# A change to a kernel

A Trainium2 kernel in raw Bass. Each change is traced through the code before it is run; then its result is given, and at the end why.

## The inputs

From the reference program:

~~~python
kernel_name = 'mk_adaln_d1_jaxref_r8_8e65b1'
~~~

The reference program's inputs, by name, type and shape:

~~~text
L0_attn_x: float32 [4, 1024, 128]
L0_attn_Wq: float32 [128, 128]
L0_attn_Wk: float32 [128, 128]
L0_attn_Wv: float32 [128, 128]
L0_attn_Wf: float32 [16, 128]
L0_attn_Wg1: float32 [8, 128]
L0_attn_Wg2: float32 [128, 8]
L0_attn_ln_w: float32 [128]
L0_attn_Wo: float32 [128, 128]
L0_ffn_router_w: float32 [8, 128]
L0_ffn_expert_bias: float32 [8]
L0_ffn_w1: float32 [8, 256, 128]
L0_ffn_w3: float32 [8, 256, 128]
L0_ffn_w2: float32 [8, 128, 256]
L0_ffn_sw1: float32 [2, 256, 128]
L0_ffn_sw3: float32 [2, 256, 128]
L0_ffn_sw2: float32 [2, 128, 256]
L0_c: float32 [4, 128]
L0_wmod: float32 [128, 768]
~~~

## The kernel

This version passes the check below. Parts that the changes do not touch are left out, as marked.

~~~python
from contextlib import ExitStack
import concourse.bass as bass
from concourse import mybir
ALU = mybir.AluOpType
ACT = mybir.ActivationFunctionType
AX = mybir.AxisListType
F32 = mybir.dt.float32
F32R = mybir.dt.float32r
I32 = mybir.dt.int32
U32 = mybir.dt.uint32
P = 128
TB = 512
NT = TB // P
RSQRT_SEED = 0x5F3759DF
def wait(eng, sem, value):
    if isinstance(value, int) and value <= 0:
        return
    eng.wait_ge(sem, value)
class Chain:
    def __init__(self, eng, sem, before):
        self.eng, self.sem, self.before, self.n = eng, sem, before, 0
    def __call__(self, ins):
        self.n += 1
        ins.then_inc(self.sem, 1)
        self.eng.wait_ge(self.sem, self.before + self.n)
def rsqrt(dve, link, y, x, t, s):
    link(dve.tensor_scalar(t.bitcast(I32), x.bitcast(I32), 1, None, ALU.logical_shift_right))
    link(dve.tensor_scalar(y.bitcast(I32), t.bitcast(I32), -1, RSQRT_SEED, ALU.mult, ALU.add))
    link(dve.tensor_tensor(t, x, y, ALU.mult))
    link(dve.scalar_tensor_tensor(t, t, -0.5, y, ALU.mult, ALU.mult))
    link(dve.scalar_tensor_tensor(y, t, 1.5, y, ALU.add, ALU.mult))
    root = 0.375 ** 0.5
    link(dve.scalar_tensor_tensor(t, x, root, y, ALU.mult, ALU.mult))
    link(dve.tensor_tensor(s, t, y, ALU.mult))
    link(dve.scalar_tensor_tensor(t, s, -1.25 / root, s, ALU.add, ALU.mult))
    link(dve.scalar_tensor_tensor(y, t, 1.875, y, ALU.add, ALU.mult))
RSQRT_STEPS = 9
U = 12
RING = 4
AHEAD, BEHIND = 2, 2
LOAD = 2
DIAG_LATE, KEEP = 4, 7
def build(nc, x, cmod, attw, wg12, w13T, w2T, bias, consts, ids, tiles, pads, H, out):
    B, N, D = x.shape
    HD = D // H
    NEXP = bias.shape[0]
    NFF = w13T.shape[1]
    NSH = NFF - NEXP
    HID = w13T.shape[2] // 2
    NB = B * N // TB
    BPB = N // TB
    NC = HID // P
    NF1 = NSH * NC
    NTOK = B * N
    REG = NTOK + P
    NTILE = tiles.shape[1] - NEXP
    TURNS = NTILE // U
    ROW = P + 1
    NQ = 2 * H
    assert NQ * HD // 2 == P
    assert D == P and NC == 2 and NEXP == 8 and NSH == 2 and HD == 8 and N % TB == 0
    assert NTILE % U == 0 and U % RING == 0 and NTILE >= 2 * NTOK // P + NEXP - 1 and TURNS >= 3
    h_dram = nc.dram_tensor("h_dram", [NEXP * REG + (NTILE - 2 * NTOK // P) * P, ROW], F32).ap()
    y_dram = nc.dram_tensor("y_dram", [2 * NTOK + pads.shape[0] * P, P], F32).ap()
    y_tiles = y_dram[0:2 * NTOK].rearrange("(n p) d -> p n d", p=P)
    x_tiles = x.rearrange("b (k t p) d -> (b k) p t d", t=NT, p=P)
    out_tiles = out.rearrange("b (k t p) d -> p (b k t) d", t=NT, p=P)
    with ExitStack() as ctx:
        def sb(name, shape, dt=F32):
            return ctx.enter_context(nc.sbuf_tensor(name, shape, dt))
        def sem(name):
            return ctx.enter_context(nc.semaphore(name))
        def parts(whole, *widths):
            ends = [sum(widths[:n + 1]) for n in range(len(widths))]
            return [whole[:, e - w:e] for e, w in zip(ends, widths)]
        consts_sb = sb("consts_sb", list(consts.shape))
        ident, head_ones, center, before, ones, mean_col, expert_no, keep, region = \
            parts(consts_sb, P, H, P, P, P, 1, NEXP, NB, NEXP)
        ids_sb = sb("ids_sb", [P, 2, NB * NT], I32)
        tiles_sb = sb("tiles_sb", [1, NTILE + NEXP])
        tile_no, one_row = tiles_sb[:, 0:NTILE], tiles_sb[:, NTILE:NTILE + NEXP]
        spread_v = sb("spread_v", [P, HD, P], F32R)
        gather_v = sb("gather_v", [P, 2, NQ])
# ... lines 84 to 124 left out
        NSQ = NT * H + 2 * NT
# ... lines 126 to 130 left out
        S = sb("S", [P, HD, TB])
# ... lines 132 to 146 left out
        dif = sb("dif", [P, NT])
        wt = sb("wt", [P, 2, NB * NT])
        tanh_d = sb("tanh_d", [P, NT])
        chosen = sb("chosen", [P, 2, NT, NEXP])
# ... lines 151 to 154 left out
        G = G.rearrange("p (c n) -> p c n", n=TB)
# ... lines 156 to 177 left out
        y_in = [w13_all, y_second]
        total = S
        diag = [a.rearrange("p (k t n) -> p k t n", t=NT, n=P) for a in
                (*parts(work, *[2 * TB] * 5), *parts(w2_gain[:, :, :, :].rearrange("p b c n -> p (b c n)"), *[2 * TB] * 2),
                 qT[:, :, :].rearrange("p a n -> p (a n)"))]
        ff = [ctx.enter_context(nc.psum_tensor(f"ff{n}", [P, TB], F32)) for n in range(4)]
        ybank = ctx.enter_context(nc.psum_tensor("ybank", [P, TB], F32))
        at = [ctx.enter_context(nc.psum_tensor(f"at{n}", [P, TB], F32)) for n in range(2)]
        obank = ctx.enter_context(nc.psum_tensor("obank", [P, TB], F32))
        abank, bbank = ff[2], ff[3]
        sum_banks = ff
# ... lines 189 to 247 left out
        s_tanh = sem("s_tanh")
        s_wt = sem("s_wt")
        s_early = sem("s_early")
        s_pos = sem("s_pos")
# ... lines 252 to 260 left out
        s_shared = sem("s_shared")
        s_xsh = sem("s_xsh")
        s_wog = sem("s_wog")
        s_woc = sem("s_woc")
# ... lines 265 to 267 left out
        s_scan = [sem(f"s_scan{n}") for n in range(2)]
        s_tab = sem("s_tab")
        s_prow = sem("s_prow")
        s_table = sem("s_table")
        s_pad = sem("s_pad")
        s_trow = [sem(f"s_trow{u}") for u in range(U)]
        s_yrow = [sem(f"s_yrow{u}") for u in range(U)]
        s_tr = sem("s_tr")
        s_th = sem("s_th")
        s_staged = sem("s_staged")
        s_tf1 = sem("s_tf1")
        s_tsilu = sem("s_tsilu")
        s_tG = sem("s_tG")
        s_tf2 = sem("s_tf2")
        s_ty = sem("s_ty")
        s_yin = [sem(f"s_yin{b}") for b in range(NB)]
        s_diag = sem("s_diag")
        s_diag_late = sem("s_diag_late")
        s_sum = sem("s_sum")
        s_fin = sem("s_fin")
        s_out3 = sem("s_out3")
        s_store = sem("s_store")
        TGT_STEPS = 3
        RT_STEPS = 5
        block = ctx.enter_context(nc.Block())
        def on(f, b, *a):
            if 0 <= b < NB:
                f(b, *a)
        def half(v):
            return v % 2
        def scans(b, v):
            return HD // 2 * b + v // 2 + 1
        def squares(b):
            return (x_sq_end, t_sq_end, mu_end) if b == NB - 1 else (x_sq, t_sq, mu)
        def token_rows(b):
            return h2_spare if b == NB - 2 else h2
        def hidden(b, n):
            return (G[:, n, :] if b < NB - 1 else (qT, decay)[n // NC][:, n % NC, :])
        def pair_of(b, n):
            return (abank, bbank) if b > NB - 3 and n % 2 == 0 else (ff[0], ff[1])
        def down_bank(b):
            return obank if b == NB - 2 else ff[0]
        def wait_scatter(eng, b):
            if b >= 0:
                eng.wait_ge(s_scatter[b % 2], 16 * 2 * NT * (b // 2 + 1))
        def projected(b, n):
            return abank if b else (abank, bbank, at[1], obank, bbank)[n]
        ORDER = (1, 3, 2, 4, 0)
        def turns(eng, body):
            for q in range(TURNS):
                body(q, q == 0, q == TURNS - 1)
        def step(f, q, u, off, first, last):
            turn, slot = divmod(u + off, U)
            if not (first and turn < 0) and not (last and turn > 0):
                f(q + turn if turn else q, slot)
        def expert_numbers(j, engine):
            return nc.values_load_multi_w_load_instructions(
                tile_expert[0:1, bass.ds(j, LOAD * U)], engines=(engine,), min_val=0, max_val=NEXP - 1,
                skip_runtime_bounds_check_because="the table holds minima with NEXP - 1")[1]
        @block.sync
        def _(sp):
            sp.dma_start(xall[:, 0:NT, :], x_tiles[0]).then_inc(ld["x0"], 16)
            sp.dma_start(cmod_sb[:, :], cmod).then_inc(ld["mod"], 16)
            sp.dma_start(wg_sb[:, :], wg12).then_inc(ld["attw"], 16)
            sp.dma_start(attw_sb[:, :], attw).then_inc(ld["attw"], 16)
            sp.dma_start(consts_sb[:, :], consts).then_inc(ld["consts"], 16)
            sp.dma_start(xall[:, NT:2 * NT, :], x_tiles[1]).then_inc(ld["x1"], 16)
            for b in range(2, NB):
                sp.dma_start(xall[:, b * NT:(b + 1) * NT, :], x_tiles[b]).then_inc(ld["xrest"], 16)
            sp.dma_start(bias_sb[:, :], bias.partition_broadcast(P)).then_inc(ld["table"], 16)
            sp.dma_start(ids_sb[:, :, :], ids).then_inc(ld["table"], 16)
            sp.dma_start(tiles_sb[:, :], tiles).then_inc(ld["table"], 16)
            sp.dma_start(w13, w13T[:, 0:NSH, :]).then_inc(ld["w13"], 16)
            sp.dma_start(w2_sb[:, :, :, :], w2T).then_inc(ld["w2"], 16)
            sp.dma_start(w13_all[:, :, :], w13T[:, NSH:, :]).then_inc(ld["w13_all"], 16)
            sp.dma_start(h_dram[NEXP * REG:, :].rearrange("(n p) w -> n p w", p=P),
                         pads[NEXP:, :, :]).then_inc(s_pad, 16)
            sp.wait_ge(s_prow, 1)
            pad_rows = nc.values_load_multi_w_load_instructions(
                pad_row[0:1, :], engines=(mybir.EngineType.SP,), min_val=0, max_val=(NEXP - 1) * REG + NTOK,
                skip_runtime_bounds_check_because="a region holds NTOK rows and a tile more")[1]
            for e in range(NEXP):
                sp.dma_start(h_dram[bass.ds(pad_rows[e], P), :], pads[e, :, :]).then_inc(s_pad, 16)
            sp.wait_ge(s_table, 1)
            sp.wait_ge(s_pad, 16 * (NEXP + 1))
            wait_scatter(sp, NB - 2)
            wait_scatter(sp, NB - 1)
            def body(q, first, last):
                for u in range(U):
                    r = sp.value_load(tile_row[0:1, bass.ds(q * U + u, 1)], min_val=0, max_val=h_dram.shape[0] - P)
                    wait(sp, s_yrow[u], 16 * q)
                    sp.dma_start(rows[:, u, :], h_dram[bass.ds(r, P), :]).then_inc(s_trow[u], 16)
            turns(sp, body)
            for u in range(U):
                sp.wait_ge(s_yrow[u], 16 * TURNS)
            for b in range(NB):
                for k in range(2):
                    sp.dma_start(y_in[k][:, b, :].rearrange("p (t n) -> p t n", n=P),
                                 y_tiles[:, (k * NB + b) * NT:(k * NB + b + 1) * NT, :]).then_inc(s_yin[b], 16)
            for b in range(NB):
                sp.wait_ge(s_out3, b + 1)
                sp.dma_start(out_tiles[:, b * NT:(b + 1) * NT, :], xall[:, b * NT:(b + 1) * NT, :]).then_inc(s_store, 16)
            sp.wait_ge(s_store, 16 * NB)
        LD = {"consts": 16, "mod": 16, "attw": 2 * 16, "x0": 16, "x1": 16, "xrest": (NB - 2) * 16, "w13": 16, "w13_all": 16, "w2": 16, "table": 3 * 16}
        @block.tensor
        def _(pe):
            def split3(dst, w_hi, w_lo, h_hi, h_lo):
                pe.matmul(dst, w_hi, h_hi, start=True, stop=False)
                pe.matmul(dst, w_hi, h_lo, start=False, stop=False)
                return pe.matmul(dst, w_lo, h_hi, start=False, stop=True)
            pe.wait_ge(ld["mod"], LD["mod"])
            pe.wait_ge(s_sc, 1)
            for n, j in enumerate((0, 1, 3, 4)):
                ins = pe.matmul(ff[0][:, n * B:(n + 1) * B], wmod_sb[:, j * P:(j + 1) * P], sc[:, :], start=True, stop=True)
            ins.then_inc(s_mod, 1)
            pe.wait_ge(ld["attw"], LD["attw"])
            pe.matmul(bbank[:, 0:P], wg1_sb[:, :], wg2_sb[:, :], start=True, stop=True).then_inc(s_mod, 1)
            def by_row(bank, j):
                pe.wait_ge(s_scw, 1)
                pe.wait_ge(s_ready, 1)
                for b in range(B):
                    ins = pe.matmul(bank[:, b * P:(b + 1) * P], sc_wide[:, b, :], wmod_sb[:, j * P:(j + 1) * P],
                                    start=True, stop=True)
                ins.then_inc(s_rows, 1)
            def transpose_x1(b):
                wait(pe, s_xn1, b + 1)
                wait(pe, s_khat, b)
                for t in range(NT):
                    ins = pe.transpose(abank[:, t * P:(t + 1) * P], xn1[:, t, :], ident[:, :])
                ins.then_inc(s_t1, 1)
            def project(b, n):
                if n == 0:
                    wait(pe, s_hT_hi, b + 1)
                    wait(pe, s_hT_lo, b + 1)
                elif b:
                    wait(pe, s_act, 5 * b + n)
                elif n == len(ORDER) - 1:
                    pe.wait_ge(s_act, 2)
                w = ORDER[n]
                split3(projected(b, n)[:, :], watt_hi[:, w, :], watt_lo[:, w, :], hT_hi[:, :], hT_lo[:, :]).then_inc(s_proj, 1)
            def k_norms(b):
                wait(pe, s_ksq, b + 1)
                wait(pe, s_rs, RSQRT_STEPS * b)
                wait(pe, s_tgt, TGT_STEPS * (b - 3))
                wait(pe, s_var2, b - 2)
                for t in range(NT):
                    ins = pe.matmul(x_sq[:, t * H:(t + 1) * H], ksq[:, t * P:(t + 1) * P], head_ones[:, :],
                                    start=True, stop=True)
                ins.then_inc(s_n2, 1)
            def transpose_rn(b):
                wait(pe, s_rnw, b + 1)
                wait(pe, s_act, 5 * b + 5 if b else 1)
                for t in range(NT):
                    ins = pe.transpose(abank[:, t * P:(t + 1) * P],
                                       rn_wide[:, t, :, :].rearrange("p h k -> p (h k)"), ident[:, :])
                ins.then_inc(s_rnT, 1)
            def spread(b, v):
                if v == 0:
                    wait(pe, s_v_hi, b + 1)
                    wait(pe, s_v_lo, b + 1)
                wait(pe, s_scan[half(v)], scans(b, v) - 1)
                pe.matmul(at[half(v)][:, :], spread_v[:, v, :], vT_hi[:, :], start=True, stop=False)
                pe.matmul(at[half(v)][:, :], spread_v[:, v, :], vT_lo[:, :], start=False, stop=True).then_inc(s_vb, 1)
            def gather(b, k):
                if k == 0:
                    wait(pe, s_og, b)
                    wait(pe, s_qS, (HD - 1) * b + HD // 2)
                    if b == 0:
                        pe.wait_ge(s_gather, 2)
                else:
                    wait(pe, s_qS, (HD - 1) * (b + 1))
                    wait(pe, s_q7, b + 1)
                for n in range(HD // 2):
                    v = k * HD // 2 + n
                    product = qS[:, v, :] if v < HD - 1 else khat[:, b % 2, :]
                    ins = pe.matmul(obank[n * NQ:(n + 1) * NQ, :], gather_v[:, k, :], product, start=(k == 0), stop=(k == 1),
                                    tile_position=(0, n * NQ))
                ins.then_inc(s_red, 1)
            def project_out(b, rows_out):
                bank = at[0] if b == NB - 1 else bbank
                wait(pe, s_og, b + 1)
                if b < NB - 1:
# ... lines 450 to 452 left out
                for t in range(NT):
                    ins = pe.matmul(bank[:, t * P:(t + 1) * P], og[:, t * P:(t + 1) * P], wo_c[:, b // BPB, :],
                                    start=True, stop=True)
                ins.then_inc(s_out, 1)
# ... lines 457 to 494 left out
            def transpose_back(b):
                bank = at[0] if b == NB - 1 else abank if b == NB - 2 else bbank
                wait(pe, s_h2T, b + 1)
                if b == NB - 2:
                    wait(pe, s_khat, NB)
                elif b == NB - 1:
                    wait(pe, s_x2, NB)
                for t in range(NT):
                    ins = pe.transpose(bank[:, t * P:(t + 1) * P], h2T[:, t * P:(t + 1) * P], ident[:, :])
                ins.then_inc(s_hb, 1)
# ... lines 505 to 533 left out
            def down(b):
                wait(pe, s_G, NF1 * (b + 1))
                if b == 0:
                    pe.wait_ge(s_w2g, B)
                for t in range(NT):
                    for n in range(NF1):
                        ins = pe.matmul(down_bank(b)[:, t * P:(t + 1) * P], hidden(b, n)[:, t * P:(t + 1) * P],
                                        w2_gain[:, b // BPB, n, :], start=(n == 0), stop=(n == NF1 - 1))
                ins.then_inc(s_f2, 1)
# ... lines 543 to 642 left out
            def rows_T(q, u):
                j = q * U + u
                wait(pe, s_trow[u], 16 * q + 16)
                wait(pe, s_th, j - 1)
                pe.transpose(at[u % 2][:, 0:P], rows[:, u, 0:P], ident[:, :]).then_inc(s_tr, 1)
            def first(q, u):
                j = q * U + u
                wait(pe, s_th, j + 1)
                wait(pe, s_staged, j + 1)
                wait(pe, s_tG, j - RING + 1)
                for c in range(2 * NC):
                    ins = pe.matmul(ff[u % RING][:, c * P:(c + 1) * P], stage[u % RING][:, c * P:(c + 1) * P], t_h[:, u % RING, :],
                                    start=True, stop=True)
                ins.then_inc(s_tf1, 1)
            def second(q, u):
# ... lines 658 to 660 left out
                e = experts[j % (LOAD * U)]
                bank = (ybank, obank)[u % 2]
                wait(pe, s_tG, j + 1)
                wait(pe, s_ty, j - 1)
                for c in range(NC):
                    ins = pe.matmul(bank[:, 0:P], t_G[:, u % RING, c * P:(c + 1) * P],
                                    w_2[:, bass.ds(e * HID + c * P, P)], start=(c == 0), stop=(c == NC - 1))
                ins.then_inc(s_tf2, 1)
            def body(q, start, end):
                for u in range(U):
                    first(q, u)
                    step(rows_T, q, u, AHEAD, start, end)
                    step(second, q, u, -BEHIND, start, end)
                if end:
                    for n in range(BEHIND):
                        second(q, U - BEHIND + n)
            for u in range(AHEAD):
                rows_T(0, u)
            turns(pe, body)
            for _ in range(KEEP):
                pe.matmul(at[0][:, :], ident[:, :], xall[:, 0:NT, :].rearrange("p t n -> p (t n)"), start=True, stop=True)
            for b in range(NB):
                if b < DIAG_LATE:
                    pe.wait_ge(s_diag, b + 1)
                else:
                    pe.wait_ge(s_diag_late, b - DIAG_LATE + 1)
                pe.wait_ge(s_yin[b], 32)
                wait(pe, s_fin, b - len(sum_banks) + 1)
                for t in range(NT):
                    for k in range(2):
                        ins = pe.matmul(sum_banks[b % len(sum_banks)][:, t * P:(t + 1) * P], diag[b][:, k, t, :],
                                        y_in[k][:, b, t * P:(t + 1) * P], start=(k == 0), stop=(k == 1))
                ins.then_inc(s_sum, 1)
        @block.scalar
        def _(act):
            act.wait_ge(ld["mod"], LD["mod"])
            act.activation(sc[:, :], c_sb[:, :], ACT.Silu).then_inc(s_sc, 1)
            def normalise_x1(b):
                wait(act, s_st1, min(b, 3) + 1)
                wait(act, s_t1, b)
                for t in range(NT):
                    col = b * NT + t
                    ins = act.activation(xn1[:, t, :], xall[:, col, :], ACT.Identity, bias=nmr1[:, col:col + 1],
                                         scale=rstd1[:, col:col + 1])
                ins.then_inc(s_xn1, 1)
            def modulate_1(b):
                wait(act, s_t1, b + 1)
                wait(act, s_hT_lo, b)
                act.activation(hT[:, :], abank[:, :], ACT.Identity, bias=shift1[:, b:b + 1], scale=scale1[:, b:b + 1]) \
                    .then_inc(s_hT, 1)
                wait(act, s_hT, b + 1)
                wait(act, s_proj, 5 * b)
                act.activation(hT_hi[:, :], hT[:, :], ACT.Copy).then_inc(s_hT_hi, 1)
            def activate(b, n, dst, func, scale=1.0):
                wait(act, s_proj, 5 * b + n + 1)
                act.activation(dst, projected(b, n)[:, :], func, scale=scale).then_inc(s_act, 1)
            def take_k(b):
                wait(act, s_khat, b)
                activate(b, 0, kT[:, :], ACT.Silu)
                wait(act, s_n2, b)
                wait(act, s_act, 5 * b + 1)
                act.activation(ksq[:, :], kT[:, :], ACT.Square).then_inc(s_ksq, 1)
            def take_decay(b):
                wait(act, s_scan[1], scans(b - 2, HD - 1))
                activate(b, 1, decay[:, b % 2, :], ACT.Tanh, 0.5)
            def finish_decay(b):
                wait(act, s_act, 5 * b + 2)
                act.activation(decay[:, b % 2, :], decay[:, b % 2, :], ACT.Copy, bias=0.5, scale=0.5).then_inc(s_decay, 1)
            def take_v(b):
                wait(act, s_v_lo, b)
                activate(b, 2, vT[:, :], ACT.Silu)
            def split_v(b):
                wait(act, s_vb, HD * b)
                wait(act, s_act, 5 * b + 3)
                act.activation(vT_hi[:, :], vT[:, :], ACT.Copy).then_inc(s_v_hi, 1)
            def take_gate(b):
                wait(act, s_og, b - 1)
                activate(b, 3, gate[:, b % 2, :], ACT.Tanh, 0.5)
            def take_q(b):
                wait(act, s_qS, (HD - 1) * (b - 1))
                wait(act, s_q7, b - 1)
                activate(b, 4, qT[:, b % 2, :], ACT.Silu)
            def square_o(b):
                wait(act, s_og, b + 1)
                wait(act, s_var, b)
                act.activation(oc_sq[:, :], og[:, :], ACT.Square).then_inc(s_sq, 1)
            def square_mean(b):
                wait(act, s_var, b + 1)
                wait(act, s_varc, b)
                act.activation(mean_sq[:, :], squares(b)[2], ACT.Square).then_inc(s_musq, 1)
            def widen_norms(b):
                wait(act, s_rs, RSQRT_STEPS * (b + 1))
                wait(act, s_rnT, b)
                act.activation(rn_wide[:, :, :, :], rn.rearrange("p (t h) -> p t h", h=H).unsqueeze(3)
                               .broadcast_to([P, NT, H, HD]), ACT.Copy).then_inc(s_rnw, 1)
            def normalise_x2(b):
                wait(act, s_st2, b + 1)
                wait(act, s_t2, b)
                for t in range(NT):
                    ins = act.activation(xn2[:, t, :], xall[:, b * NT + t, :], ACT.Identity, bias=nmr2[:, t:t + 1],
                                         scale=rstd2[:, t:t + 1])
                ins.then_inc(s_xn2, 1)
            def modulate_2(b):
                wait(act, s_t2, b + 1)
                wait(act, s_logit, b)
                wait(act, s_hb, b)
                wait(act, s_h2_lo, b)
                bank = at[1] if b == NB - 1 else bbank
                act.activation(h2T[:, :], bank[:, :], ACT.Identity, bias=shift2[:, b:b + 1], scale=scale2[:, b:b + 1]) \
                    .then_inc(s_h2T, 1)
            def split_h2(b):
                wait(act, s_f1, NF1 * b)
                wait(act, s_h2T, b + 1)
                act.activation(h2T_hi[:, :], h2T[:, :], ACT.Copy).then_inc(s_h2_hi, 1)
            def take_rows(b):
                bank = at[0] if b == NB - 1 else abank if b == NB - 2 else bbank
                wait(act, s_hb, b + 1)
                if b < NB - 2:
# ... lines 779 to 787 left out
            def silu_chunk(b, n):
                wait(act, s_G, NF1 * b + n - 1)
                wait(act, s_f1, NF1 * b + n + 1)
                act.activation(silu[:, n % NC, :], pair_of(b, n)[0][:, :], ACT.Silu).then_inc(s_silu, 1)
            def weigh(b):
                wait(act, s_dif, b + 1)
                wait(act, s_wt, b)
                act.activation(tanh_d[:, :], dif[:, :], ACT.Tanh, scale=0.5).then_inc(s_tanh, 1)
            def take_shared(b):
                wait(act, s_f2, b + 1)
                wait(act, s_xsh, b)
                act.activation(shared[:, :, :], down_bank(b)[:, :].rearrange("p (t n) -> p t n", n=P), ACT.Copy).then_inc(s_shared, 1)
            def split_w13():
                for e in range(NSH):
                    act.activation(w13_hi[:, e, :], w13[:, e, :], ACT.Copy).then_inc(s_w13_hi, 1)
            normalise_x1(0)
            act.wait_ge(s_watt, 1)
            act.activation(watt_hi[:, :, :], watt[:, :, :], ACT.Copy).then_inc(s_watt_hi, 1)
            act.wait_ge(s_ready, 1)
            modulate_1(0)
# ... lines 808 to 815 left out
            def first_period():
# ... lines 817 to 827 left out
                act.wait_ge(s_woc, 1)
                act.activation(wo_c[:, :, :], bbank[:, :].rearrange("p (b n) -> p b n", n=P), ACT.Copy).then_inc(s_woc, 1)
            def period(i):
                on(modulate_1, i + 1)
# ... lines 832 to 888 left out
            def take_rows_T(q, u):
                j = q * U + u
                wait(act, s_tr, j + 1)
                wait(act, s_tf1, j - RING + 1)
                act.activation(t_h[:, u % RING, :], at[u % 2][:, 0:P], ACT.Copy).then_inc(s_th, 1)
            def silu_rows(q, u):
                j = q * U + u
                wait(act, s_tf1, j + 1)
                wait(act, s_tG, j - 1)
                act.activation(t_silu[:, u % 2, :], ff[u % RING][:, 0:HID], ACT.Silu).then_inc(s_tsilu, 1)
            def take_y(q, u):
                j = q * U + u
                wait(act, s_tf2, j + 1)
                wait(act, s_yrow[u], 16 * q)
                act.activation(y_sb[:, u, :], (ybank, obank)[u % 2][:, 0:P], ACT.Copy).then_inc(s_ty, 1)
            def body(q, start, end):
                for u in range(U):
                    silu_rows(q, u)
                    step(take_rows_T, q, u, AHEAD, start, end)
                    step(take_y, q, u, -BEHIND, start, end)
                if end:
                    for n in range(BEHIND):
                        take_y(q, U - BEHIND + n)
            for u in range(AHEAD):
                take_rows_T(0, u)
            turns(act, body)
            act.wait_ge(s_wt, NB)
            for b in range(DIAG_LATE, NB):
                for k in range(2):
                    for t in range(NT):
                        ins = act.activation(diag[b][:, k, t, :], ident[:, :], ACT.Copy,
                                             scale=wt[:, k, b * NT + t:b * NT + t + 1])
                ins.then_inc(s_diag_late, 1)
        @block.gpsimd
        def _(pool):
            def split_h(b):
                wait(pool, s_hT_hi, b + 1)
                wait(pool, s_proj, 5 * b)
                pool.tensor_tensor(hT_lo[:, :], hT[:, :], hT_hi[:, :].bitcast(F32), ALU.subtract).then_inc(s_hT_lo, 1)
            def split_v(b):
                wait(pool, s_vb, HD * b)
                wait(pool, s_v_hi, b + 1)
                pool.tensor_tensor(vT_lo[:, :], vT[:, :], vT_hi[:, :].bitcast(F32), ALU.subtract).then_inc(s_v_lo, 1)
            def split_h2(b):
                wait(pool, s_f1, NF1 * b)
                wait(pool, s_h2_hi, b + 1)
                pool.tensor_tensor(h2T_lo[:, :], h2T[:, :], h2T_hi[:, :].bitcast(F32), ALU.subtract).then_inc(s_h2_lo, 1)
            def query(b, v):
                wait(pool, s_scan[half(v)], scans(b, v))
                wait(pool, s_red, 2 * (b - 1) + 1 + v // (HD // 2))
                if v == 0:
                    wait(pool, s_act, 5 * b + 5)
                pool.tensor_tensor(qS[:, v, :], S[:, v, :], qT[:, b % 2, :], ALU.mult).then_inc(s_qS, 1)
            def add_shared(b):
                wait(pool, s_shared, b + 1)
                x_b = xall[:, b * NT:(b + 1) * NT, :]
                pool.tensor_tensor(x_b, x_b, shared[:, :, :], ALU.add).then_inc(s_xsh, 1)
            def number_rows(b):
                wait(pool, s_hrow, b + 1)
                own = ids_sb[:, :, b * NT:(b + 1) * NT]
                pool.tensor_copy(token_rows(b)[:, :, :, P].bitcast(I32), own).then_inc(s_ids, 1)
            def scatter(b, first, last):
# ... lines 951 to 955 left out
                for n in range(first, last):
                    k, t = divmod(n, NT)
                    pool.indirect_dma_start(
                        out=h_dram[:, :], out_offset=bass.IndirectOffsetOnAxis(ap=target_i[:, b % 2, k, t:t + 1], axis=0),
                        in_=token_rows(b)[:, k, t, :], in_offset=None).then_inc(s_scatter[b % 2], 16)
            def score_gap(b):
                wait(pool, s_rt, RT_STEPS * b + 2)
                wait(pool, s_tanh, b)
                pool.tensor_tensor(dif[:, :], top[:, :, 0], top[:, :, 1], ALU.subtract).then_inc(s_dif, 1)
            def weights(b):
                wait(pool, s_tanh, b + 1)
                for k, sign in enumerate((0.5, -0.5)):
                    ins = pool.tensor_scalar(wt[:, k, b * NT:(b + 1) * NT], tanh_d[:, :], sign, 0.5, ALU.mult, ALU.add)
                ins.then_inc(s_wt, 1)
            def split_w13():
                for e in range(NSH):
                    pool.wait_ge(s_w13_hi, e + 1)
                    pool.tensor_tensor(w13_lo[:, e, :], w13[:, e, :], w13_hi[:, e, :].bitcast(F32), ALU.subtract) \
                        .then_inc(s_w13_lo, 1)
            def gain_w2(a, b):
                if a == 0:
                    pool.wait_ge(s_gains, 2)
                    pool.wait_ge(ld["w2"], LD["w2"])
                w2 = w2_sb[:, 0:NSH, :, :].rearrange("p e c n -> p (e c) n")
                for k in range(a, b):
                    pool.tensor_tensor(w2_gain[:, k, :, :], w2, gain_b[:, k, :].unsqueeze(1).broadcast_to([P, NF1, P]), ALU.mult) \
                        .then_inc(s_w2g, 1)
# ... lines 983 to 990 left out
            def first_period():
                split_h(1)
                query(0, 0)
                query(0, 1)
                query(0, 2)
                query(0, 3)
                split_w13()
                query(0, 4)
                split_v(1)
# ... lines 1000 to 1041 left out
                weights(c)
                number_rows(c)
                scatter(c, 0, 8)
                add_shared(b)
                add_shared(c)
            first_period()
            for i in range(1, NB):
                period(i)
            drain()
            def body(q, start, end):
                for u in range(U):
                    j = q * U + u
                    wait(pool, s_ty, j + 1)
                    wait(pool, s_trow[u], 16 * q + 16)
                    pool.indirect_dma_start(
                        out=y_dram[:, :], out_offset=bass.IndirectOffsetOnAxis(ap=rows[:, u, P:P + 1].bitcast(I32), axis=0),
                        in_=y_sb[:, u, :], in_offset=None).then_inc(s_yrow[u], 16)
            turns(pool, body)
        @block.vector
        def _(dve):
            link = Chain(dve, s_set, 0)
            def raw_statistics(a, b):
                for t in range(a, b):
                    ins = dve.bn_stats(bn[:, t, :], xall[:, t, :])
                link(ins)
            def statistics_1(a, b, bank=None):
                var, spare = (var1[:, a:b], tmp1[:, a:b]) if bank is None else (bank[:, 0:b - a], bank[:, b - a:2 * (b - a)])
                for t in range(a, b):
                    ins = dve.bn_aggr(mv[:, t, :], bn[:, t, :])
                link(ins)
                link(dve.tensor_scalar(var, mv[:, a:b, 1], 1e-5, None, ALU.add))
                rsqrt(dve, link, rstd1[:, a:b], var, spare, tmp1[:, a:b])
                dve.scalar_tensor_tensor(nmr1[:, a:b], mv[:, a:b, 0], -1.0, rstd1[:, a:b], ALU.mult, ALU.mult) \
                    .then_inc(s_st1, 1)
            dve.memset(x_sq[:, NT * H:], 1.0)
            dve.wait_ge(ld["x0"], LD["x0"])
            raw_statistics(0, NT)
# ... lines 1079 to 1081 left out
            for n, dst, one in ((0, shift1, 0.0), (1, scale1, 1.0), (2, shift2, 0.0), (3, scale2, 1.0)):
                ins = dve.tensor_scalar(dst[:, :].rearrange("p (b k) -> p b k", k=BPB),
                                        m[:, n * B:(n + 1) * B].unsqueeze(2).broadcast_to([P, B, BPB]), one, None, ALU.add)
            ins.then_inc(s_ready, 1)
            dve.wait_ge(ld["attw"], LD["attw"])
# ... lines 1087 to 1104 left out
            dve.tensor_copy(base[:, :], region[:, :])
            def gains(n, bank, dst, sign, size):
                g = bank[:, :].rearrange("p (b n) -> p b n", n=P)
                dve.wait_ge(s_rows, n + 1)
                dve.tensor_scalar(sign, g, 0.0, 2.0, ALU.is_ge, ALU.mult)
                link(dve.tensor_scalar(size, g, -1.0, 0.25, ALU.mult, ALU.max))
                link(dve.tensor_tensor(size, size, g, ALU.max))
                link(dve.scalar_tensor_tensor(dst[:, :, :], sign, -1.0, size, ALU.add, ALU.mult))
                dve.nop().then_inc(s_gains, 1)
            def fold_gain_a():
                link(dve.tensor_scalar(wo_ln[:, :], wo_sb[:, :], lnw_sb[:, 0:1], None, ALU.mult))
                link(dve.tensor_tensor(xn2[:, :, :], gain_a[:, :, :], wo_ln[:, :].unsqueeze(1).broadcast_to([P, B, P]), ALU.mult))
                dve.nop().then_inc(s_wog, 1)
            table = [1, NTILE, NEXP]
            def pads_known(link):
                link(dve.tensor_copy(pad_row[:, :], base[0:1, :]))
                dve.nop().then_inc(s_prow, 1)
            def count_tiles(link):
                link(dve.tensor_tensor(counts[:, :], base[0:1, :], region[0:1, :], ALU.subtract))
                link(dve.tensor_scalar(ntiles_i[:, :], counts[:, :], float(P - 1), None, ALU.add))
                link(dve.tensor_scalar(ntiles_i[:, :], ntiles_i[:, :], P.bit_length() - 1, None, ALU.logical_shift_right))
                link(dve.tensor_copy(ntiles[:, :], ntiles_i[:, :]))
                link(dve.tensor_tensor_scan(last[:, :], one_row, ntiles[:, :], 0.0, ALU.mult, ALU.add))
                link(dve.tensor_scalar(jump[:, :], ntiles[:, :], float(-P), float(REG), ALU.mult, ALU.add))
            def tiles_past(link):
                link(dve.tensor_tensor(past[:, :, :], tile_no.unsqueeze(2).broadcast_to(table),
                                       last[:, :].unsqueeze(1).broadcast_to(table), ALU.is_ge))
                link(dve.tensor_tensor(skip[:, :, :], past[:, :, :], jump[:, :].unsqueeze(1).broadcast_to(table), ALU.mult))
            def table_of_tiles(link):
                link(dve.tensor_reduce(tile_sum[:, 0, :], past[:, :, :], AX.X, ALU.add))
                link(dve.tensor_reduce(tile_sum[:, 1, :], skip[:, :, :], AX.X, ALU.add))
                link(dve.tensor_scalar(tile_expert[:, :], tile_sum[:, 0, :], float(NEXP - 1), None, ALU.min))
                link(dve.scalar_tensor_tensor(tile_row[:, :], tile_no, float(P), tile_sum[:, 1, :], ALU.mult, ALU.add))
                dve.nop().then_inc(s_table, 1)
            wide = [P, NT, NEXP]
# ... lines 1140 to 1142 left out
            def update(b, v):
                if v == 0:
                    wait(dve, s_khat, b + 1)
                wait(dve, s_vb, HD * b + v + 1)
                dve.tensor_tensor(at[half(v)][:, :], at[half(v)][:, :], khat[:, b % 2, :], ALU.mult).then_inc(s_upd[half(v)], 1)
# ... lines 1148 to 1159 left out
            def last_query(b):
                wait(dve, s_upd[1], scans(b, HD - 1))
                wait(dve, s_scan[1], scans(b, HD - 1))
                wait(dve, s_act, 5 * b + 5)
                dve.tensor_tensor(khat[:, b % 2, :], S[:, HD - 1, :], qT[:, b % 2, :], ALU.mult).then_inc(s_q7, 1)
            def gate_o(b):
                wait(dve, s_red, 2 * b + 2)
                wait(dve, s_act, 5 * b + 4)
                wait(dve, s_var, b)
                wait(dve, s_sq, b)
                dve.scalar_tensor_tensor(og[:, :], gate[:, b % 2, :], 1.0, obank[:, :], ALU.add, ALU.mult).then_inc(s_og, 1)
            def clamp_norms(b):
                wait(dve, s_n2, b + 1)
                wait(dve, s_musq, b - 1)
                dve.tensor_scalar(x_sq[:, 0:NT * H], x_sq[:, 0:NT * H], 1e-24, None, ALU.max).then_inc(s_n2c, 1)
            def o_variance(b):
                wait(dve, s_var, b + 1)
                wait(dve, s_musq, b + 1)
                ovar = squares(b)[0][:, NT * H:NT * H + NT]
                dve.scalar_tensor_tensor(ovar, ovar, 4e-5, mean_sq[:, :], ALU.add, ALU.subtract).then_inc(s_varc, 1)
            def roots(n, a, z, norms, ovars, vars2):
                wait(dve, s_n2c, norms)
                wait(dve, s_varc, ovars)
                wait(dve, s_var2, vars2)
                wait(dve, s_xn2, vars2 - 1)
                if a == 0:
                    wait(dve, s_rnw, min(n, NB))
                sq, spare, _ = squares(ovars - 1)
                rsqrt(dve, Chain(dve, s_rs, RSQRT_STEPS * n), rsq[:, a:z], sq[:, a:z], spare[:, a:z], rtmp[:, a:z])
            def widen_norms(b):
                wait(dve, s_rnT, b)
                dve.tensor_copy(rn_wide[:, :, :, :], rn.rearrange("p (t h) -> p t h", h=H).unsqueeze(3)
                                .broadcast_to([P, NT, H, HD])).then_inc(s_rnw, 1)
            def normalise_k(b):
                wait(dve, s_rnT, b + 1)
                wait(dve, s_red, 2 * (b - 1))
                dve.tensor_tensor(khat[:, b % 2, :], abank[:, :], kT[:, :], ALU.mult).then_inc(s_khat, 1)
            def residual(b):
                wait(dve, s_out, b + 1)
                bank = at[0] if b == NB - 1 else bbank
                for t in range(NT):
                    o = bank[:, t * P:(t + 1) * P]
                    xt = xall[:, b * NT + t, :]
                    ins = dve.scalar_tensor_tensor(xt, o, orstd[:, t:t + 1], xt, ALU.mult, ALU.add)
                ins.then_inc(s_x2, 1)
# ... lines 1205 to 1216 left out
            def variance_2(b):
                wait(dve, s_st, 2 * b + 2)
                dve.tensor_scalar(squares(b)[0][:, NT * H + NT:], mv2[:, :, 1], 1e-5, None, ALU.add).then_inc(s_var2, 1)
            def offset_2(b):
                wait(dve, s_xn2, b)
                dve.scalar_tensor_tensor(nmr2[:, :], mv2[:, :, 0], -1.0, rstd2[:, :], ALU.mult, ALU.mult).then_inc(s_st2, 1)
# ... lines 1223 to 1239 left out
            def mark(b):
                wait(dve, s_rt, RT_STEPS * b + RT_STEPS - 1)
                wait(dve, s_pos, b)
                dve.tensor_reduce(both[:, :, :], hot[:, :, :, :].rearrange("p k t e -> p t e k"), AX.X, ALU.add) \
                    .then_inc(s_early, 1)
                dve.nop().then_inc(s_rt, 1)
            def targets(b):
# ... lines 1247 to 1249 left out
                link(dve.tensor_tensor(place, place, base[:, :].unsqueeze(1).broadcast_to(wide), ALU.add))
                dve.tensor_tensor(base[:, :], base[:, :], pos[:, NT * NEXP:], ALU.add).then_inc(s_base, 1)
                link(dve.tensor_tensor(chosen[:, :, :, :], hot[:, :, :, :], place.unsqueeze(1).broadcast_to(pair), ALU.mult))
                wait_scatter(dve, b - 2)
# ... lines 1254 to 1256 left out
            def product(b, n):
                if b < NB - 1:
                    wait(dve, s_f2, b)
                wait(dve, s_silu, NF1 * b + n + 1)
                dve.tensor_tensor(hidden(b, n), pair_of(b, n)[1][:, :], silu[:, n % NC, :], ALU.mult).then_inc(s_G, 1)
# ... lines 1262 to 1378 left out
            def bring(q, u):
                j = q * U + u
                if j % (LOAD * U) == 0:
                    experts[:] = expert_numbers(j, mybir.EngineType.DVE)
                wait(dve, s_tf1, j - RING + 1)
                dve.tensor_copy(stage[u % RING], w_all[:, bass.ds(experts[j % (LOAD * U)] * 2 * HID, 2 * HID)]).then_inc(s_staged, 1)
            def gated(q, u):
                j = q * U + u
                wait(dve, s_tsilu, j + 1)
                wait(dve, s_tf2, j - RING + 1)
                dve.tensor_tensor(t_G[:, u % RING, :], ff[u % RING][:, HID:2 * HID], t_silu[:, u % 2, :], ALU.mult) \
                    .then_inc(s_tG, 1)
            def body(q, start, end):
                for u in range(U):
                    step(bring, q, u, AHEAD, start, end)
                    gated(q, u)
            for u in range(AHEAD):
                bring(0, u)
            turns(dve, body)
            def diagonals(b):
                for k in range(2):
                    ins = dve.tensor_tensor(diag[b][:, k, :, :], ident[:, :].unsqueeze(1).broadcast_to([P, NT, P]),
                                            wt[:, k, b * NT:(b + 1) * NT].unsqueeze(2).broadcast_to([P, NT, P]), ALU.mult)
                ins.then_inc(s_diag, 1)
            def gain_sum(b):
                dve.wait_ge(s_sum, b + 1)
                dve.tensor_tensor(total[:, b, :].rearrange("p (t n) -> p t n", n=P),
                                  sum_banks[b % len(sum_banks)][:, :].rearrange("p (t n) -> p t n", n=P),
                                  gain_b[:, b // BPB, :].unsqueeze(1).broadcast_to([P, NT, P]), ALU.mult).then_inc(s_fin, 1)
            def add_x(b):
                dve.wait_ge(s_fin, b + 1)
                x_b = xall[:, b * NT:(b + 1) * NT, :]
                dve.tensor_tensor(x_b, total[:, b, :].rearrange("p (t n) -> p t n", n=P), x_b, ALU.add).then_inc(s_out3, 1)
            dve.wait_ge(s_wt, NB)
            dve.wait_ge(s_xsh, NB)
            for b in range(DIAG_LATE):
                diagonals(b)
            for b in range(NB):
                gain_sum(b)
                if b >= 1:
                    add_x(b - 1)
            add_x(NB - 1)
def gathered_order(H, HD):
    return [h * HD + half * (HD // 2) + n for n in range(HD // 2) for half in range(2) for h in range(H)]
def constants(H, HD, NEXP, NB, BPB):
    import numpy as np
    p = np.arange(P)
    parts = [
        np.eye(P),
        p[:, None] // HD == np.arange(H)[None, :],
        np.eye(P) - 1.0 / P,
        p[:, None] < p[None, :],
        np.ones((P, P)),
        np.full((P, 1), 1.0 / P),
        np.broadcast_to(np.arange(NEXP), (P, NEXP)),
        np.broadcast_to(np.arange(NB) % BPB != 0, (P, NB)),
        np.broadcast_to(np.arange(NEXP) * (NB * TB + P), (P, NEXP)),
    ]
    return np.concatenate([np.asarray(a, np.float32) for a in parts], axis=1)
def tables(NTOK, NEXP):
    import numpy as np
    tile = np.arange(NTOK // P)
    ids = np.arange(P)[:, None, None] + tile[None, None, :] * P + np.array([0, NTOK])[None, :, None]
    full = 2 * NTOK // P
    ntile = -(-(full + NEXP - 1) // U) * U
    pads = np.zeros((NEXP + ntile - full, P, P + 1), np.float32)
    pads[:, :, P] = (2 * NTOK + np.arange(pads.shape[0] * P, dtype=np.int32)).reshape(-1, P).view(np.float32)
    row = np.concatenate([np.arange(ntile), np.ones(NEXP)]).astype(np.float32).reshape(1, -1)
    return ids.astype(np.int32), row, pads
def kernel(L0_attn_x, L0_attn_Wq, L0_attn_Wk, L0_attn_Wv, L0_attn_Wf, L0_attn_Wg1, L0_attn_Wg2, L0_attn_ln_w,
           L0_attn_Wo, L0_ffn_router_w, L0_ffn_expert_bias, L0_ffn_w1, L0_ffn_w3, L0_ffn_w2, L0_ffn_sw1, L0_ffn_sw3,
           L0_ffn_sw2, L0_c, L0_wmod):
    import numpy as np
    import concourse.bacc as bacc
    from concourse.bass_utils import run_bass_kernel_spmd
    x = np.asarray(L0_attn_x)
    B, N, D = x.shape
    H = L0_attn_Wf.shape[0]
    NEXP, HID = L0_ffn_w1.shape[:2]
    NC = HID // P
    order = gathered_order(H, D // H)
    w1 = np.concatenate([np.asarray(L0_ffn_sw1), np.asarray(L0_ffn_w1)])
    w3 = np.concatenate([np.asarray(L0_ffn_sw3), np.asarray(L0_ffn_w3)])
    w2 = np.concatenate([np.asarray(L0_ffn_sw2), np.asarray(L0_ffn_w2)])
    NFF = w1.shape[0]
    w13 = np.stack([w1, w3], axis=1)
    ids, tiles, pads = tables(B * N, NEXP)
    arrays = {
        "x": x,
        "cmod": np.concatenate([np.asarray(L0_c).T, np.asarray(L0_wmod)], axis=1),
        "attw": np.concatenate([np.asarray(w).T for w in (L0_attn_Wq, L0_attn_Wk, L0_attn_Wv, L0_attn_Wf)]
                               + [np.asarray(L0_attn_Wo).T[order], np.asarray(L0_attn_ln_w).reshape(D, 1)[order], np.asarray(L0_ffn_router_w).T], axis=1),
        "wg12": np.concatenate([np.asarray(L0_attn_Wg1), np.asarray(L0_attn_Wg2).T[:, order]], axis=1),
        "w13T": w13.transpose(3, 0, 1, 2).reshape(D, NFF, 2 * HID),
        "w2T": w2.reshape(NFF, D, NC, P).transpose(3, 0, 2, 1),
        "bias": np.asarray(L0_ffn_expert_bias),
        "consts": constants(H, D // H, NEXP, B * N // TB, N // TB),
        "ids": ids,
        "tiles": tiles,
        "pads": pads,
# ... lines 1479 to 1481 left out
    for name, a in arrays.items():
        a = np.ascontiguousarray(a)
        in_map[f"in_{name}"] = a
        args.append(nc.dram_tensor(f"in_{name}", a.shape, mybir.dt.from_np(a.dtype), kind="ExternalInput").ap())
    args.append(H)
    args.append(nc.dram_tensor("out_0", x.shape, mybir.dt.from_np(x.dtype), kind="ExternalOutput").ap())
# ... lines 1488 to 1491 left out
~~~

## The check

Each version is built for the chip and then run in the instruction-level simulator with its race detector on. The run must end, and the outputs must be finite and agree with the reference within bounds. A version can fail by a data race, a semaphore race, a deadlock, NaN or inf, wrong values, a read of memory that it has not written, or a refusal by the build. The simulator fills memory that was never written with NaN and refuses most reads of bytes that still belong to an earlier tile.

## Change 1, to the kernel above

~~~diff
--- before.py
+++ after.py
@@ -39,7 +39,7 @@
 RING = 4
 AHEAD, BEHIND = 2, 2
 LOAD = 2
-DIAG_LATE, KEEP = 4, 7
+BY_DVE, BY_ACT, SCALED, KEEP = (0, 1, 3), (4, 6, 7), (2, 5), 7
 def build(nc, x, cmod, attw, wg12, w13T, w2T, bias, consts, ids, tiles, pads, H, out):
     B, N, D = x.shape
     HD = D // H
@@ -62,7 +62,7 @@
     assert NTILE % U == 0 and U % RING == 0 and NTILE >= 2 * NTOK // P + NEXP - 1 and TURNS >= 3
     h_dram = nc.dram_tensor("h_dram", [NEXP * REG + (NTILE - 2 * NTOK // P) * P, ROW], F32).ap()
     y_dram = nc.dram_tensor("y_dram", [2 * NTOK + pads.shape[0] * P, P], F32).ap()
-    y_tiles = y_dram[0:2 * NTOK].rearrange("(n p) d -> p n d", p=P)
+    y_tiles = y_dram[0:2 * NTOK].rearrange("(b k p t) d -> b k p t d", k=2, p=P, t=NT)
     x_tiles = x.rearrange("b (k t p) d -> (b k) p t d", t=NT, p=P)
     out_tiles = out.rearrange("b (k t p) d -> p (b k t) d", t=NT, p=P)
     with ExitStack() as ctx:
@@ -283,12 +283,16 @@
         s_yin = [sem(f"s_yin{b}") for b in range(NB)]
         s_diag = sem("s_diag")
         s_diag_late = sem("s_diag_late")
+        s_scaled = sem("s_scaled")
+        s_added = sem("s_added")
         s_sum = sem("s_sum")
         s_fin = sem("s_fin")
         s_out3 = sem("s_out3")
         s_store = sem("s_store")
         TGT_STEPS = 3
         RT_STEPS = 5
+        SUMMED = [b for b in range(NB) if b not in SCALED]
+        FIN = (0, 1, 3, 4, 2, 6, 7, 5)
         block = ctx.enter_context(nc.Block())
         def on(f, b, *a):
             if 0 <= b < NB:
@@ -363,9 +367,9 @@
             for b in range(NB):
                 for k in range(2):
                     sp.dma_start(y_in[k][:, b, :].rearrange("p (t n) -> p t n", n=P),
-                                 y_tiles[:, (k * NB + b) * NT:(k * NB + b + 1) * NT, :]).then_inc(s_yin[b], 16)
-            for b in range(NB):
-                sp.wait_ge(s_out3, b + 1)
+                                 y_tiles[b, k]).then_inc(s_yin[b], 16)
+            for n, b in enumerate(FIN):
+                sp.wait_ge(s_out3, n + 1)
                 sp.dma_start(out_tiles[:, b * NT:(b + 1) * NT, :], xall[:, b * NT:(b + 1) * NT, :]).then_inc(s_store, 16)
             sp.wait_ge(s_store, 16 * NB)
         LD = {"consts": 16, "mod": 16, "attw": 2 * 16, "x0": 16, "x1": 16, "xrest": (NB - 2) * 16, "w13": 16, "w13_all": 16, "w2": 16, "table": 3 * 16}
@@ -680,15 +684,20 @@
             for _ in range(KEEP):
                 pe.matmul(at[0][:, :], ident[:, :], xall[:, 0:NT, :].rearrange("p t n -> p (t n)"), start=True, stop=True)
             for b in range(NB):
-                if b < DIAG_LATE:
-                    pe.wait_ge(s_diag, b + 1)
+                if b in SCALED:
+                    continue
+                if b in BY_DVE:
+                    pe.wait_ge(s_diag, BY_DVE.index(b) + 1)
                 else:
-                    pe.wait_ge(s_diag_late, b - DIAG_LATE + 1)
+                    pe.wait_ge(s_diag_late, BY_ACT.index(b) + 1)
                 pe.wait_ge(s_yin[b], 32)
-                wait(pe, s_fin, b - len(sum_banks) + 1)
+                n = SUMMED.index(b)
+                bank = sum_banks[n % len(sum_banks)]
+                if n >= len(sum_banks):
+                    pe.wait_ge(s_fin, FIN.index(SUMMED[n - len(sum_banks)]) + 1)
                 for t in range(NT):
                     for k in range(2):
-                        ins = pe.matmul(sum_banks[b % len(sum_banks)][:, t * P:(t + 1) * P], diag[b][:, k, t, :],
+                        ins = pe.matmul(bank[:, t * P:(t + 1) * P], diag[b][:, k, t, :],
                                         y_in[k][:, b, t * P:(t + 1) * P], start=(k == 0), stop=(k == 1))
                 ins.then_inc(s_sum, 1)
         @block.scalar
@@ -913,12 +922,20 @@
                 take_rows_T(0, u)
             turns(act, body)
             act.wait_ge(s_wt, NB)
-            for b in range(DIAG_LATE, NB):
+            for b in BY_ACT:
                 for k in range(2):
                     for t in range(NT):
                         ins = act.activation(diag[b][:, k, t, :], ident[:, :], ACT.Copy,
                                              scale=wt[:, k, b * NT + t:b * NT + t + 1])
                 ins.then_inc(s_diag_late, 1)
+            for b in SCALED:
+                act.wait_ge(s_yin[b], 32)
+                for k in range(2):
+                    for t in range(NT):
+                        c = slice(t * P, (t + 1) * P)
+                        ins = act.activation(y_in[k][:, b, c], y_in[k][:, b, c], ACT.Copy,
+                                             scale=wt[:, k, b * NT + t:b * NT + t + 1])
+                ins.then_inc(s_scaled, 1)
         @block.gpsimd
         def _(pool):
             def split_h(b):
@@ -1057,6 +1074,9 @@
                         out=y_dram[:, :], out_offset=bass.IndirectOffsetOnAxis(ap=rows[:, u, P:P + 1].bitcast(I32), axis=0),
                         in_=y_sb[:, u, :], in_offset=None).then_inc(s_yrow[u], 16)
             turns(pool, body)
+            for n, b in enumerate(SCALED):
+                pool.wait_ge(s_scaled, n + 1)
+                pool.tensor_tensor(total[:, b, :], y_in[0][:, b, :], y_in[1][:, b, :], ALU.add).then_inc(s_added, 1)
         @block.vector
         def _(dve):
             link = Chain(dve, s_set, 0)
@@ -1401,23 +1421,28 @@
                                             wt[:, k, b * NT:(b + 1) * NT].unsqueeze(2).broadcast_to([P, NT, P]), ALU.mult)
                 ins.then_inc(s_diag, 1)
             def gain_sum(b):
-                dve.wait_ge(s_sum, b + 1)
+                if b in SCALED:
+                    dve.wait_ge(s_added, SCALED.index(b) + 1)
+                    both_sums = total[:, b, :]
+                else:
+                    dve.wait_ge(s_sum, SUMMED.index(b) + 1)
+                    both_sums = sum_banks[SUMMED.index(b) % len(sum_banks)][:, :]
                 dve.tensor_tensor(total[:, b, :].rearrange("p (t n) -> p t n", n=P),
-                                  sum_banks[b % len(sum_banks)][:, :].rearrange("p (t n) -> p t n", n=P),
+                                  both_sums.rearrange("p (t n) -> p t n", n=P),
                                   gain_b[:, b // BPB, :].unsqueeze(1).broadcast_to([P, NT, P]), ALU.mult).then_inc(s_fin, 1)
             def add_x(b):
-                dve.wait_ge(s_fin, b + 1)
+                dve.wait_ge(s_fin, FIN.index(b) + 1)
                 x_b = xall[:, b * NT:(b + 1) * NT, :]
                 dve.tensor_tensor(x_b, total[:, b, :].rearrange("p (t n) -> p t n", n=P), x_b, ALU.add).then_inc(s_out3, 1)
             dve.wait_ge(s_wt, NB)
             dve.wait_ge(s_xsh, NB)
-            for b in range(DIAG_LATE):
+            for b in BY_DVE:
                 diagonals(b)
-            for b in range(NB):
+            for n, b in enumerate(FIN):
                 gain_sum(b)
-                if b >= 1:
-                    add_x(b - 1)
-            add_x(NB - 1)
+                if n >= 1:
+                    add_x(FIN[n - 1])
+            add_x(FIN[NB - 1])
 def gathered_order(H, HD):
     return [h * HD + half * (HD // 2) + n for n in range(HD // 2) for half in range(2) for h in range(H)]
 def constants(H, HD, NEXP, NB, BPB):
@@ -1438,7 +1463,8 @@
 def tables(NTOK, NEXP):
     import numpy as np
     tile = np.arange(NTOK // P)
-    ids = np.arange(P)[:, None, None] + tile[None, None, :] * P + np.array([0, NTOK])[None, :, None]
+    block, t = divmod(tile, NT)
+    ids = np.arange(P)[:, None, None] * NT + (block * 2 * TB + t)[None, None, :] + np.array([0, TB])[None, :, None]
     full = 2 * NTOK // P
     ntile = -(-(full + NEXP - 1) // U) * U
     pads = np.zeros((NEXP + ntile - full, P, P + 1), np.float32)
~~~

### Trace

1. The diff, in order.
- Constants: `DIAG_LATE` goes; `BY_DVE=(0,1,3)`, `BY_ACT=(4,6,7)`, `SCALED=(2,5)` arrive; `KEEP` stays 7.
- `y_tiles`: DRAM view becomes `(b k p t) d -> b k p t d`.
- New semaphores `s_scaled`, `s_added`; lists `SUMMED`, `FIN`.
- Sync: loads into `y_in[k][:, b, :]` use `y_tiles[b, k]`; output stores follow `FIN` on `s_out3`.
- Tensor: skips `SCALED`; new waits on `s_diag`, `s_diag_late`, `s_fin`; banks `ff` by index in `SUMMED`.
- Scalar: diagonals for `BY_ACT`; in-place scaling of `y_in[0/1]` for 2 and 5.
- GpSimd: adds both halves into `total[:, b, :]`.
- Vector: `gain_sum`, `add_x`, their order, and `diagonals` over `BY_DVE`.
- `tables`: `ids` renumbered.

2. Size. `FIN` names eight blocks. `diag` is built with 5+2+1 = 8 entries, and `wo_c` reshapes all 512 columns of `bbank` into B = 4 groups of 128. NB is a multiple of 4 and at most 8. NB = 8 fits, so `SUMMED` = [0,1,3,4,6,7].

3. Do the new ids match the new view? The view gives row ((b*2+k)*128+p)*4+t = 1024b + 512k + 4p + t. `ids` is `p*NT + (block*2*TB + t) + {0,TB}` = 4p + 1024·block + t + 512k. First: b=0,k=0,p=0,t=0 gives 0. Middle: b=3,k=1,p=5,t=2 gives 3072+512+20+2 = 3606 both ways. Last: 7168+512+508+3 = 8191 = 2·4096−1. It is a bijection over 0..8191, and the pads still start at 8192. The broadcast shape is [128,2,32], as `ids_sb` needs. `divmod` of an array by 4 returns two arrays. The scatter column order in `number_rows` is still `b*NT+t`, matching `wt`, so every row of `y_dram` that is read gets written.

4. The load. Source `y_tiles[b,k]` is [128,4,128] with partition step 512 elements; the destination is [128,4,128]. Dim 0 is the partition on both sides and the inner runs are contiguous. All `s_yrow[u]` are waited to `16 * TURNS` before the first load, so the indirect DMAs have landed; the Trainium skill's DMA page says the full count is what shows that the data has landed. Two loads raise `s_yin[b]` to 32, and every waiter asks for 32, so partial counts cannot pass.

5. Diagonals. Vector increments `s_diag` in order 0,1,3, giving 1,2,3; Tensor waits `BY_DVE.index(b)+1` = 1,2,3. Scalar increments `s_diag_late` for 4,6,7; Tensor waits 1,2,3. The buffers 0,1,3 were already Vector's and 4,6,7 Scalar's, so no write moves to another engine. Buffers 2 and 5 have no writer and, through `continue`, no reader.

6. Sum banks. n = 0..5 takes ff0, ff1, ff2, ff3, ff0, ff1. First use: has the expert loop left these banks? `s_diag` ≥ 1 comes after Vector's last `gated`, which waited for `s_tsilu` of the last tile, hence for Scalar's last read of `ff`. Reuse: block 6 waits `s_fin` ≥ `FIN.index(0)+1` = 1; block 7 waits ≥ 2, after gain_sum(1) read ff1. `s_fin` rises only in `FIN` order on Vector, so 1 means block 0 and 2 means block 1. Block 3 now uses ff2 and block 4 ff3, both fresh. Each (t) pair opens and closes before the next t in one bank, so no open group is cleared.

7. Vector by hand. n=0: gain_sum(0) waits s_sum 1. n=1: gain_sum(1) waits 2, add_x(0) waits s_fin 1. n=2: block 3, s_sum 3, bank 2; n=3: block 4, s_sum 4, bank 3. n=4: block 2 waits s_added 1. n=5: block 6, s_sum 5, bank 0. n=6: block 7, s_sum 6, bank 1. n=7: block 5, s_added 2, add_x(7). Finally add_x(5) waits s_fin 8. `s_out3` rises in `FIN` order; Sync stores `FIN[n]` at n+1. These counts agree.

8. Scaling on Scalar. `act.wait_ge(s_yin[b], 32)` precedes the eight activations, each with identical input and output regions of 128 columns, so in-place work is elementwise. The scale is a [P,1] SBUF pointer from `wt`, which `act.wait_ge(s_wt, NB)` covers. Could Tensor read these scaled halves? It skips 2 and 5. Could a store to `s_scaled` cover only the last of eight? The PSUM page of the Trainium skill calls the ScalarE queue strict FIFO, with engine-attached updates firing on completion, so the last increment stands behind the seven before it.

9. GpSimd add. Operands: `y_in[0]`, `y_in[1]`, `total`, all SBUF, which the engine may touch. Dtype: Sync loads both `y_in` from F32 DRAM, and the DMA page ties casts to GpSimd-issued DMA, so both are F32; `S` is F32. Each Q7 core needs data from Scalar only, which `s_scaled` orders.

10. Could the write to `total` = `S` rows 2 and 5 meet an old access? `S` is last used in the expert loop, through its views `rows`, `y_sb` and `t_silu`, after the scans, the GpSimd queries and `last_query` on Vector (row 7). The chain is s_scaled ← s_yin ← s_yrow all ← s_ty all ← s_tf2 all ← s_tG all, and Vector raised `s_tG` after all its earlier phases, including `bring`. Any older reader on Vector, Tensor or Scalar lies behind that chain. Row 2 is written by GpSimd, then by gain_sum(2) after `s_added` 1; the other rows written by Vector meanwhile are disjoint. The lines that define `y_second` are left out; if it shared row b with `S`, the add would still be elementwise in place, and nothing more is claimed.

11. `xall`. The KEEP matmuls read block 0; add_x(0) runs after s_sum ≥ 1, raised by a later Tensor matmul, and matmuls complete in order. The `s_xsh` wait still precedes all of Vector's additions.

12. Deadlock? Scalar's scaling needs Sync's loads; GpSimd then needs Scalar; Vector at n=4 needs GpSimd. Tensor's block 6 needs s_fin 1, reached before n=4. Sync issues all loads before its first `s_out3` wait. There is no cycle. The two extra semaphores are small growth; the total cannot be formed from the printed lines.

13. Values: wt0·y0 + wt1·y1, then gain, then x. That is the diagonal product in another form, in fp32. No fault remains. The riskiest access is GpSimd's write of `total[:, b, :]`, closed by `pool.wait_ge(s_scaled, n + 1)` before it and `dve.wait_ge(s_added, ...)` after it. The forecast is a pass.

Verdict before the run: it passes the check (chance of passing: 91 in 100).

### Result

The version passed the check. It also gave the right result on a Trainium2 chip.

## Why change 1 passed

A near version deadlocked:

~~~text
DeadlockException: Deadlock detected!
simulate(): machine quiescent with 17 timeline(s) still parked — deadlock:
  core 0 I-1230: parked on SemWait { wait: SyncWait { sync_type: semaphore, id: 240, ant_name: Some("s_out3"), wait_mode: sem_ge_imm, wait_value: Some(1), wait_reg: None }, receive_overhead_ns: 0 }
  core 0 I-4834: parked on SemWait { wait: SyncWait { sync_type: semaphore, id: 234, ant_name: Some("s_diag"), wait_mode: sem_ge_imm, wait_value: Some(1), wait_reg: None }, receive_overhead_ns: 12 }
[cut]
~~~

From that version to this one:

~~~diff
--- before.py
+++ after.py
@@ -1435,4 +1435,8 @@
                 x_b = xall[:, b * NT:(b + 1) * NT, :]
                 dve.tensor_tensor(x_b, total[:, b, :].rearrange("p (t n) -> p t n", n=P), x_b, ALU.add).then_inc(s_out3, 1)
+            dve.wait_ge(s_wt, NB)
+            dve.wait_ge(s_xsh, NB)
+            for b in BY_DVE:
+                diagonals(b)
             for n, b in enumerate(FIN):
                 gain_sum(b)
~~~

The easiest break is the start of the final sum. Tensor's block 0 waits with `pe.wait_ge(s_diag, BY_DVE.index(b) + 1)`, and the only increments of `s_diag` are inside `diagonals(b)`. The definition of that function raises nothing. The loop `for b in BY_DVE:` with `diagonals(b)` calls it three times, giving 1, 2, 3 for Tensor's blocks 0, 1, 3, and it stands before `gain_sum(0)`, which waits for `s_sum` 1.

The near version lacks that loop and the two waits before it. Its message shows one instruction parked on `s_diag` at 1 and another on `s_out3` at 1. By the code these are Tensor's block 0 and Sync's first store. Vector is likely parked on `s_sum` at 1 between them, in the part that is cut. The deciding rule comes from the code: a wait needs an increment that some engine issues.

The restored `dve.wait_ge(s_wt, NB)` orders the reads of `wt` behind GpSimd's `weights`. `dve.wait_ge(s_xsh, NB)` orders `add_x` behind GpSimd's `add_shared` on `xall`. The loss of either wait alone was not run.

The trace in hindsight. The forecast was right. Steps 5 and 12 decided it: step 5 matches the `s_diag` counts 1, 2, 3 with Tensor's waits, and step 12 finds no cycle. Step 5 states that Vector increments `s_diag` without quoting the call loop, which is the very thing the near version lacks; the printed loop supports it. Step 13 ranked GpSimd's write of `total` as riskiest, and its two waits do close it. Step 10 touched the left-out definition of `y_second`, and the simulator run with its race detector raised nothing there. The chip run gave the right result, which agrees with the row numbering in step 3.

To carry over. When blocks of a final sum are shared out anew among engines, check that each producer function is still called, once for every count its consumer waits for, and before the calling engine itself waits on that consumer.
